# A change to a kernel

A Trainium2 kernel in raw Bass. Each change is traced through the code before it is run; then its result is given, and at the end why.

## The kernel

This version passes the check below. Parts that the changes do not touch are left out, as marked.

~~~python
from contextlib import ExitStack
import concourse.bass as bass
from concourse import mybir
ALU = mybir.AluOpType
ACT = mybir.ActivationFunctionType
AX = mybir.AxisListType
F32 = mybir.dt.float32
F16 = mybir.dt.float16
I32 = mybir.dt.int32
P = 128
LN_EPS = 1e-5
BN_EPS = 1e-5
# ... lines 13 to 15 left out
QUAD = 4
BPS = 2 * QUAD
STEPS = 10
GN = STEPS * BPS * W
# ... lines 20 to 23 left out
    def link(ins):
        count[0] += 1
        ins.then_inc(sem, 1)
        eng.wait_ge(sem, count[0])
# ... lines 28 to 34 left out
def gnn_moe_kernel(nc, x, src, dst, eps, gw1, gb1, gw2, gb2, gamma, beta, rw, rb, ew1, eb1, ew2, eb2, out):
    N, D = x.shape
    E = src.shape[0]
    H = gw1.shape[1]
    NE, _, EH = ew1.shape
    T = ceil_div(N, P)
# ... lines 41 to 44 left out
    GROUPS = ceil_div(N, GN)
    NP = GROUPS * GN
    BLOCKS = NP // W
    BC = ceil_div(BLOCKS, P)
    Z = T * W
    ZP = Z + 1
    CHUNKS = (N + NE * (P - 1)) // P
# ... lines 52 to 55 left out
    by_expert = nc.dram_tensor("by_expert", [CHUNKS * P, D], F32, kind="Internal").ap()
    slots_out = nc.dram_tensor("slots_out", [CHUNKS * P, D], F32, kind="Internal").ap()
    top = ExitStack()
    def sb(name, shape, dt, ctx=top):
        return ctx.enter_context(nc.sbuf_tensor(name, shape, dt))
    def psum(name, shape, dt, ctx):
        return ctx.enter_context(nc.psum_tensor(name, shape, dt))
    def sem(name, ctx):
        return ctx.enter_context(nc.semaphore(name))
    with top:
        ident = sb("ident", [P, P], F32)
        ones16 = sb("ones16", [P, P], F16)
        xt = sb("xt", [P, T, D], F32)
        xs = sb("xs", [P, T, D], F32)
# ... lines 70 to 96 left out
        dve, act_, pe_, pool_ = nc.vector, nc.scalar, nc.tensor, nc.gpsimd
# ... lines 98 to 103 left out
        def turn_row(c, turned_ps):
            for i in range(2):
                last = pe_.transpose(turned_ps[:, i, c * P:(c + 1) * P], rowsf[:, c, i, :], ident[:])
            return last
        def unpack_rows(link, c0, c1, counted=None):
# ... lines 109 to 125 left out
        BATCH = 4
        batches = [(t, min(BATCH, T - t)) for t in range(0, T, BATCH)]
        def turn_self(pe, i, selfT, self_turned, self_kept):
            t0, n = batches[i]
            if i >= 1:
                pe.wait_ge(self_kept, KD * i)
            for k in range(KD):
                for j in range(n):
                    last = pe_.transpose(selfT[:, k, j * P:(j + 1) * P], xs[:, t0 + j, k * P:(k + 1) * P], ident[:])
            last.then_inc(self_turned, 1)
        def keep_self(act, i, selfT, self_turned, self_kept):
            t0, n = batches[i]
            act.wait_ge(self_turned, i + 1)
            for k in range(KD):
                act_.activation(hT[:, k, t0 * P:(t0 + n) * P], selfT[:, k, 0:n * P], ACT.Copy,
                                scale=selfw[:]).then_inc(self_kept, 1)
        class Pass:
            def __init__(self, tag, ctx):
# ... lines 144 to 150 left out
                self.s_oh, self.s_built, self.s_at, self.s_ax, self.s_h = self.sems
            def onehots(self, vec, step, u, wait):
                if wait:
                    vec.wait_ge(self.s_built, step - 1)
                for to, n, vals in ((self.zoh, ZP, z2), (self.soh, P, slo2)):
                    dve.tensor_tensor(
# ... lines 157 to 160 left out
                        ALU.is_equal).then_inc(self.s_oh, 1)
            def add(self, vec, g):
                vec.wait_ge(self.s_ax, g + 1)
                for k in range(KD):
                    cols = hT[:, k, g * GN:(g + 1) * GN]
                    dve.scalar_tensor_tensor(out=cols, in0=self.h_ps[:, g % 2, k, 0:GN], scalar=1.0 / XSCALE,
                                             in1=cols, op0=ALU.mult, op1=ALU.add).then_inc(self.s_h, 1)
            def vector_group(self, vec, g, self_kept=None):
                self.onehots(vec, g * STEPS, 0, g > 0)
                self.onehots(vec, g * STEPS + 1, 1, g > 0)
                if g == 2 and self_kept is not None:
                    vec.wait_ge(self_kept, KD * len(batches))
                if g >= 2:
                    self.add(vec, g - 2)
                with vec.Fori(1, STEPS // 2) as i:
                    self.onehots(vec, i * 2 + g * STEPS, 0, True)
                    self.onehots(vec, i * 2 + g * STEPS + 1, 1, True)
            def build(self, pe, step, u, wait):
                pe.wait_ge(self.s_oh, 2 * step + 2)
                if wait:
                    pe.wait_ge(self.s_at, 2 * step - 2)
                for b in range(BPS):
                    last = pe_.matmul(self.build_ps[:, u, b // QUAD, (b % QUAD) * ZP:(b % QUAD + 1) * ZP],
                                      self.soh[:, u, b, :], self.zoh[:, u, b, :], start=True, stop=True)
                last.then_inc(self.s_built, 1)
            def sums(self, g, t, start, stop):
                for k in range(KD):
                    for part in range(2):
                        last = pe_.matmul(
                            self.h_ps[:, g % 2, k, 0:GN],
                            xhl[:, bass.ds(t, 1), part, k * P:(k + 1) * P].rearrange("p a b -> p (a b)"),
# ... lines 192 to 198 stand in the diff
                    if g >= 1:
                        if u == 0:
                            if first:
                                pe.wait_ge(self.s_at, 2 * STEPS * g)
                            if first and g >= 3:
                                pe.wait_ge(self.s_h, KD * (g - 2))
                            if g == 1 and split_ready is not None:
# ... lines 206 to 211 stand in the diff
                self.pair(pe, g, 0, True, False, split_ready)
                with pe.Fori(1, STEPS // 2 - 1) as i:
                    self.pair(pe, g, i, False, False, split_ready)
                self.pair(pe, g, STEPS // 2 - 1, False, True, split_ready)
            def keep(self, act, g, i, u):
                act.wait_ge(self.s_built, g * STEPS + 2 * i + u + 1)
                for q in range(2):
                    to = self.at[:, g % 2, :, bass.ds((2 * i + u) * BPS * W + q * QUAD * W, QUAD * W)]
                    fr = self.build_ps[:, u, q, 0:QUAD * ZP].rearrange("p (b z) -> p b z", z=ZP)[:, :, 0:Z]
                    act_.activation(to.rearrange("p t (b r) -> p b t r", r=W),
                                    fr.rearrange("p b (t r) -> p b t r", r=W), ACT.Copy).then_inc(self.s_at, 1)
            def scalar_group(self, act, g):
                if g >= 2:
                    act.wait_ge(self.s_ax, g - 1)
                with act.Fori(0, STEPS // 2) as i:
                    self.keep(act, g, i, 0)
                    self.keep(act, g, i, 1)
        with ExitStack() as ctx:
            headi = sb("headi", [EPART, 1], I32, ctx)
# ... lines 231 to 247 left out
            one = Pass("", ctx)
# ... lines 249 to 267 left out
            s_turnedk = sem("turned_rows_kept", ctx)
# ... lines 269 to 275 left out
            s_xs = sem("xs_ready", ctx)
            s_hi = sem("hi_ready", ctx)
            s_lo = sem("lo_ready", ctx)
            s_selfw = sem("self_weight_ready", ctx)
            s_selfT = sem("self_turned", ctx)
            s_self = sem("self_kept", ctx)
# ... lines 282 to 284 left out
            def _(sp):
# ... lines 286 to 294 left out
                sp.dma_start(xt[0:LAST, T - 1, :], x[(T - 1) * P:N, :]).then_inc(s_x[XG - 1], 16)
                sp.dma_start(epsT[:], eps.rearrange("(a b) -> a b", a=1).broadcast_to([P, 1])).then_inc(s_eps, 16)
# ... lines 297 to 306 left out
                ):
                    sp.dma_start(sbuf, dram, allow_slow_non_contiguous=True).then_inc(s_w, 16)
                sp.wait_ge(s_w, 16 * 9)
            @block.gpsimd
            def _(pool):
# ... lines 312 to 314 left out
                pool_.memset(ones16[:], 1.0).then_inc(s_const, 1)
                pool_.memset(xt[:, T - 1, :], 0.0).then_inc(s_tail, 1)
# ... lines 317 to 329 left out
                pool_.memset(ones32[:], 1.0).then_inc(s_late, 1)
# ... lines 331 to 333 left out
                for i in range(XG):
                    pool.wait_ge(s_hi, i + 1)
                    t, n = i * XT, XT
                    pool_.tensor_tensor(xhl[:, t:t + n, 1, :], xs[:, t:t + n, :], xhl[:, t:t + n, 0, :],
                                        ALU.subtract).then_inc(s_lo, 1)
            @block.tensor
            def _(pe):
                pe.wait_ge(s_hb, 1)
                pe.wait_ge(s_const, 3)
                for c in range(BC):
                    last = pe_.matmul(counts_ps[:, c:c + 1], heads_below[:, c * P:(c + 1) * P],
                                      ones16[0:EPART, 0:1], start=True, stop=True)
                last.then_inc(s_hc, 1)
                pe.wait_ge(s_late, 3)
                for c in range(BC):
# ... lines 349 to 360 stand in the diff
                pe.wait_ge(s_found, 1)
                pe.wait_ge(one.s_at, 2 * STEPS * GROUPS)
                pe_.matmul(one.build_ps[0:1, 0, 0, 0:1], foundp[:], ones32[:], start=True, stop=True)\
                   .then_inc(s_sum, 1)
                one.tensor_group(pe, GROUPS)
            @block.scalar
            def _(act):
                def keep_row(c):
# ... lines 369 to 371 left out
                    s = slice(c * P, (c + 1) * P)
                    act_.activation(dstT[:, s], turned_ps[:, 0, s], ACT.Copy).then_inc(s_turnedk, 1)
                    act_.activation(srcT[:, s], turned_ps[:, 1, s], ACT.Copy).then_inc(s_turnedk, 1)
# ... lines 375 to 377 left out
                for g in range(XG):
                    if g + 1 < BC:
                        keep_row(g + 1)
                    act.wait_ge(s_xs, (g + 1) * XT)
                    act_.activation(xhl[:, g * XT:(g + 1) * XT, 0, :], xs[:, g * XT:(g + 1) * XT, :],
# ... lines 383 to 391 stand in the diff
                link = chained(vec, s_dve)
                def group_stats(g):
                    vec.wait_ge(s_x[g], 16 if g < XG - 1 else 32)
                    for t in range(g * XT, (g + 1) * XT):
                        dve.bn_stats(stats[:, t, :], xt[:, t, :]).then_inc(s_stats, 1)
# ... lines 397 to 399 left out
                dve.tensor_scalar(heads_below[:], thr[0:EPART, :], head[:], None, ALU.is_gt).then_inc(s_hb, 1)
                vec.wait_ge(s_hc, 1)
                link(dve.tensor_scalar(line[:], counts_ps[:, 0:BC], -1.0, 0.0, ALU.add, ALU.max))
                dve.tensor_copy(linei[:], line[:]).then_inc(s_line, 1)
                group_stats(0)
                for c in range(BC):
                    vec.wait_ge(s_lines[c], 16)
                    dve.tensor_scalar(junk[:, c, :], lines[:, c, :], thrc[:, c:c + 1], 0.0, ALU.is_lt, ALU.add,
                                      accum_out=below[:, c:c + 1]).then_inc(s_cnt, 1)
                    vec.wait_ge(s_cnt, c + 1)
                    link(dve.scalar_tensor_tensor(out=start[:, c:c + 1], in0=line[:, c:c + 1], scalar=float(EK),
                                                  in1=below[:, c:c + 1], op0=ALU.mult, op1=ALU.add))
# ... lines 412 to 416 left out
                for t in range(T):
                    last = dve.bn_aggr(mv[:, t, :], stats[:, t, :])
                link(last)
                dve.tensor_scalar(var[:], mv[:, :, 1], LN_EPS, None, ALU.add).then_inc(s_var, 1)
                vec.wait_ge(s_eps, 16)
                dve.tensor_scalar(selfw[:], epsT[:], 1.0, 1.0 / XSCALE, ALU.add, ALU.mult).then_inc(s_selfw, 1)
# ... lines 423 to 425 left out
                def layernorm(a, b):
                    for t in range(a, b):
                        dve.tensor_scalar(xs[:, t, :], xt[:, t, :], mv[:, t, 0:1], rstd[:, t:t + 1],
                                          ALU.subtract, ALU.mult).then_inc(s_xs, 1)
                layernorm(0, T)
                vec.wait_ge(s_turnedk, 2)
# ... lines 432 to 435 left out
                vec.wait_ge(s_turnedk, 2 * ahead)
                unpack_rows(link, 1, ahead)
                one.vector_group(vec, 1, s_self)
                vec.wait_ge(s_turnedk, 2 * BC)
                unpack_rows(link, ahead, BC)
                dve.tensor_reduce(foundp[:], found[:], AX.X, ALU.add).then_inc(s_found, 1)
# ... lines 442 to 444 left out
                dve.tensor_copy(total[:], one.build_ps[0:1, 0, 0, 0:1]).then_inc(s_totalled, 1)
# ... lines 446 to 452 left out
        with nc.If(everything != E):
            nc.all_engine_barrier()
            with ExitStack() as ctx:
                selfT = psum("selfT_again", [P, KD, 512], F32, ctx)
                s_selfT = sem("self_turned_again", ctx)
                s_self = sem("self_kept_again", ctx)
# ... lines 459 to 477 left out
            with nc.Fori(0, ceil_div(E, P)) as i:
                with ExitStack() as ctx:
# ... lines 480 to 483 left out
                    with nc.Block() as block:
# ... lines 485 to 490 left out
                        def _(pe):
                            pe.wait_ge(s_rowsf, 1)
                            for c in range(BC):
                                last = turn_row(c, turned_ps)
# ... lines 495 to 535 left out
        with ExitStack() as ctx:
# ... lines 537 to 571 left out
            def _(pe):
                def up(g, wait):
                    for m in range(KH):
                        if wait:
                            pe.wait_ge(s_relu, (g - 1) * KH + m + 1)
                        for k in range(KD):
                            last = pe_.matmul(up_ps[:, m, 0:GN], w1[:, k, m * P:(m + 1) * P],
                                              hT[:, k, bass.ds(g * GN, GN)], start=(k == 0), stop=(k == KD - 1))
                        last.then_inc(s_up, 1)
                def down(g, u, wait):
                    if wait:
                        pe.wait_ge(s_kept, (g - 1) * KD)
                    for f in range(KD):
                        for m in range(KH):
                            if f == 0:
                                pe.wait_ge(s_relu, g * KH + m + 1)
                            last = pe_.matmul(down_ps[:, u, f, 0:GN], w2[:, m, f * P:(f + 1) * P],
# ... lines 589 to 618 left out
            def _(vec):
                def keep(g, u, n):
                    for f in range(KD):
                        vec.wait_ge(s_down, g * KD + f + 1)
                        dve.tensor_scalar(hT[:, f, bass.ds(g * GN, GN)], down_ps[:, u, f, 0:GN], b2[:, f:f + 1],
                                          None, ALU.add).then_inc(s_kept, 1)
                    for f in range(KD):
                        vec.wait_ge(s_kept, g * KD + f + 1)
                        dve.bn_stats(bstats[:, f, bass.ds(g, 1), :].rearrange("p a b -> p (a b)"),
                                     hT[:, f, bass.ds(g * GN, n)]).then_inc(s_stat, 1)
# ... lines 629 to 633 left out
        onehot = sb("onehot", [P, T, NE], F16)
        row = sb("row", [P, T], I32)
        expert = sb("expert", [1, CHUNKS], I32)
        LB = 5
        NB = T // LB
        BN_ = LB * P
        HB = BN_ // 2
        with ExitStack() as ctx:
# ... lines 642 to 651 left out
            rstd2 = sb("rstd2", [P, T], F32, ctx)
            tmp2 = sb("tmp2", [P, T], F32, ctx)
            xT = sb("xT", [P, 2, KD, BN_], F32, ctx)
# ... lines 655 to 693 stand in the diff
            s_rootB = sem("bn_root", ctx)
            s_scale = sem("bn_scale", ctx)
# ... lines 696 to 709 left out
            s_oh = sem("onehot_ready", ctx)
            s_bef = sem("before_ready", ctx)
            s_rank = sem("ranks_done", ctx)
            s_new = sem("new_pages_known", ctx)
# ... lines 714 to 719 stand in the diff
            block = ctx.enter_context(nc.Block())
# ... lines 721 to 727 stand in the diff
                    pool_.iota(to, pattern, base=base, channel_multiplier=mult,
                               allow_small_or_imprecise_dtypes=True).then_inc(s_c, 1)
                pool_.affine_select(out=valid[:], in_=ones16[:, 0:NE], compare_op=ALU.is_gt, fill=0.0, base=LAST,
                                    pattern=[[0, NE]], channel_multiplier=-1).then_inc(s_c, 1)
                pool_.affine_select(out=upper[:], in_=ones16[:], compare_op=ALU.is_gt, fill=0.0, base=0,
# ... lines 733 to 742 stand in the diff
                    pool.wait_ge(s_oh, b + 1)
                    for t in range(b * LB, (b + 1) * LB):
                        pool.wait_ge(s_bef, t + 1)
                        pool_.tensor_tensor(before[:, t + 1, :], before[:, t, :], onehot[:, t, :],
                                            ALU.add).then_inc(s_bef, 1)
                def dispatch(b):
                    pool.wait_ge(s_row, b + 1)
                    for t in range(b * LB, (b + 1) * LB):
                        n = P if t < T - 1 else LAST
                        pool_.indirect_dma_start(
                            by_expert, bass.IndirectOffsetOnAxis(ap=row[0:n, t:t + 1], axis=0),
# ... lines 754 to 760 stand in the diff
                def turn_y(b):
                    pe.wait_ge(s_bn, KD * (b + 1))
                    for t in range(b * LB, (b + 1) * LB):
                        if t >= 2:
                            pe.wait_ge(s_x1, t - 1)
                        for k in range(KD):
                            last = pe_.transpose(y_ps[:, t % 2, k * P:(k + 1) * P], hT[:, k, t * P:(t + 1) * P],
                                                 ident[:])
                        last.then_inc(s_yT, 1)
                def turn_x(b):
                    for t in range(b * LB, (b + 1) * LB):
                        pe.wait_ge(s_xn, t + 1)
                        if t >= 2:
                            pe.wait_ge(s_xTk, t - 1)
                        for k in range(KD):
                            last = pe_.transpose(x_ps[:, t % 2, k * P:(k + 1) * P], xs[:, t, k * P:(k + 1) * P],
                                                 ident[:])
                        last.then_inc(s_xT, 1)
                def logits(b):
# ... lines 780 to 782 left out
                    for i in range(2):
                        for k in range(KD):
                            last = pe_.matmul(l_ps[:, i, 0:HB], rwT[:, k, :], xT[:, b % 2, k, i * HB:(i + 1) * HB],
                                              start=(k == 0), stop=(k == KD - 1))
                    last.then_inc(s_l, 1)
                def turn_logits(b):
                    pe.wait_ge(s_lk, b + 1)
                    if b >= 1:
                        pe.wait_ge(s_oh, b)
                    for j in range(LB):
                        last = pe_.transpose(lt_ps[:, j * NE:(j + 1) * NE], lT[:, b % 2, j * P:(j + 1) * P],
                                             ident[0:NE, 0:NE])
                    last.then_inc(s_lT, 1)
                def rank(b):
                    pe.wait_ge(s_bef, (b + 1) * LB + 1)
# ... lines 798 to 837 stand in the diff
                act_.activation(rootB[:], varB[:], ACT.Sqrt).then_inc(s_rootB, 1)
                act.wait_ge(s_scale, 1)
                def apply_bn(b):
                    for k in range(KD):
                        cols = hT[:, k, b * BN_:(b + 1) * BN_]
# ... lines 843 to 848 left out
                def normalise(b):
                    act.wait_ge(s_r2, b + 1)
                    for t in range(b * LB, (b + 1) * LB):
                        act_.activation(xs[:, t, :], xt[:, t, :], ACT.Identity, bias=nmr2[:, t:t + 1],
# ... lines 853 to 861 left out
                def keep_logits(b):
                    act.wait_ge(s_l, b + 1)
                    if b >= 2:
                        act.wait_ge(s_lT, b - 1)
                    act_.activation(lT[:, b % 2, :].rearrange("p (i n) -> p i n", i=2), l_ps[:, :, 0:HB],
                                    ACT.Identity, bias=rbT[:]).then_inc(s_lk, 1)
# ... lines 868 to 871 left out
                normalise(0)
                for b in range(NB):
# ... lines 874 to 881 stand in the diff
            def _(vec):
                link = chained(vec, s_dve)
                for k in range(KD):
                    last = dve.bn_aggr(mvB[:, k, :], bstats[:, k, :, :].rearrange("p g s -> p (g s)"))
                link(last)
                dve.tensor_scalar(varB[:], mvB[:, :, 1], BN_EPS, None, ALU.add).then_inc(s_varB, 1)
                vec.wait_ge(s_rootB, 1)
                rsqrt(link, dve, scaleB[:], rootB[:], varB[:], tmpB[:])
                link(dve.tensor_tensor(scaleB[:], scaleB[:], gam[:], ALU.mult))
                link(dve.tensor_tensor(tmpB[:], mvB[:, :, 0], scaleB[:], ALU.mult))
                dve.tensor_tensor(shiftB[:], bet[:], tmpB[:], ALU.subtract).then_inc(s_scale, 1)
                def residual(b):
                    for t in range(b * LB, (b + 1) * LB):
                        vec.wait_ge(s_yT, t + 1)
                        dve.tensor_tensor(xt[:, t, :], xt[:, t, :], y_ps[:, t % 2, 0:D], ALU.add)\
                           .then_inc(s_x1, 1)
                        if t > b * LB:
                            vec.wait_ge(s_x1, t)
                            dve.bn_stats(st2[:, t - 1, :], xt[:, t - 1, :]).then_inc(s_st2, 1)
                    t = (b + 1) * LB - 1
                    vec.wait_ge(s_x1, t + 1)
                    dve.bn_stats(st2[:, t, :], xt[:, t, :]).then_inc(s_st2, 1)
# ... lines 904 to 907 left out
                    ts = slice(b * LB, (b + 1) * LB)
                    dve.tensor_scalar(var2[:, ts], mv2[:, ts, 1], LN_EPS, None, ALU.add).then_inc(s_var2, 1)
                def rstd_of(b):
                    ts = slice(b * LB, (b + 1) * LB)
                    vec.wait_ge(s_root2, b + 1)
                    rsqrt(link, dve, rstd2[:, ts], root2[:, ts], var2[:, ts], tmp2[:, ts])
                    dve.scalar_tensor_tensor(out=nmr2[:, ts], in0=mv2[:, ts, 0], scalar=-1.0, in1=rstd2[:, ts],
                                             op0=ALU.mult, op1=ALU.mult).then_inc(s_r2, 1)
# ... lines 916 to 997 stand in the diff
        SLOTS = 2 * HALF
        WS = 4
        RC = CHUNKS // SLOTS
        assert CHUNKS % SLOTS == 0
        page_bound = [((b + 1) * BN_ + NE * (P - 1)) // P for b in range(NB)]
        with ExitStack() as ctx:
# ... lines 1004 to 1016 left out
            s_u = sem("expert_up", ctx)
            s_uk = sem("expert_relu", ctx)
# ... lines 1019 to 1027 stand in the diff
                halves = ceil_div(page_bound[b], HALF)
                pool.wait_ge(s_st[0], 16 * ceil_div(halves, 2))
                pool.wait_ge(s_st[1], 16 * (halves // 2))
                for t in range(b * LB, (b + 1) * LB):
                    n = P if t < T - 1 else LAST
# ... lines 1033 to 1052 stand in the diff
                    return dram.rearrange("(q p) d -> p q d", p=P)[:, bass.ds(r * SLOTS + h * HALF, HALF), :]
                def load(r, h, later):
                    if later:
                        sp.wait_ge(s_t, r * SLOTS + (h + 1) * HALF - SLOTS)
                    sp.dma_start(xg[:, h * HALF:(h + 1) * HALF, :], pages_of(by_expert, r, h))\
                      .then_inc(s_in[h], 16)
                def store(r, h):
                    sp.wait_ge(s_dk, r * SLOTS + (h + 1) * HALF)
                    sp.dma_start(pages_of(slots_out, r, h), og[:, h * HALF:(h + 1) * HALF, :])\
# ... lines 1062 to 1064 left out
                with sp.Fori(0, RC - 1) as r:
                    load(r + 1, 0, True)
                    store(r, 0)
                    load(r + 1, 1, True)
# ... lines 1069 to 1079 stand in the diff
                    if i % HALF == 0:
                        pe.wait_ge(s_in[i // HALF], (c - i) * (16 // SLOTS) + 16)
                    if later or i >= 2:
                        pe.wait_ge(s_tk, c - 1)
                    for k in range(KD):
                        last = pe_.transpose(t_ps[:, i % 2, k * P:(k + 1) * P],
                                             xg[:, i, :].rearrange("p (d k) -> p k d", k=KD)[:, k, :], ident[:])
                    last.then_inc(s_t, 1)
                def up(c, i, later):
# ... lines 1089 to 1092 left out
                    for k in range(KD):
                        last = pe_.matmul(u_ps[0:EH, i % 2, 0:P], wc[:, i % WS, k * EH:(k + 1) * EH],
                                          xgT[:, i % 2, k, :], start=(k == 0), stop=(k == KD - 1))
                    last.then_inc(s_u, 1)
                def down(c, i, later):
# ... lines 1098 to 1144 left out
            def _(vec):
# ... lines 1146 to 1154 left out
                def keep(c, i, later):
                    vec.wait_ge(s_d, c + 1)
                    if later and i % HALF == 0:
                        vec.wait_ge(s_st[i // HALF], (c - i) * (16 // SLOTS))
                    dve.tensor_scalar(og[:, i, :], d_ps[:, i % 2, 0:D], 0.0, None, ALU.max).then_inc(s_dk, 1)
                for i in range(SLOTS):
# ... lines 1161 to 1163 left out
                    if i >= 2:
                        keep(i - 2, i - 2, False)
                with vec.Fori(1, RC) as r:
                    c = r * SLOTS
                    for i in range(SLOTS):
                        if i % WS == 0:
                            es_ = experts_of(r * (SLOTS // WS) + i // WS)
                        fetch(es_[i % WS], c + i, i, True)
# ... lines 1172 to 1180 stand in the diff
def kernel(**inputs):
    import numpy as _np
    import concourse.bacc as _bacc
# ... lines 1184 to 1195 left out
~~~

## The check

Each version is built for the chip and then run in the instruction-level simulator with its race detector on. The run must end, and the outputs must be finite and agree with the reference within bounds. A version can fail by a data race, a semaphore race, a deadlock, NaN or inf, wrong values, a read of memory that it has not written, or a refusal by the build. The simulator fills memory that was never written with NaN and refuses most reads of bytes that still belong to an earlier tile.

## Change 1, to the kernel above

~~~diff
--- before.py
+++ after.py
@@ -192,7 +192,7 @@
                             self.at[:, g % 2, bass.ds(t, 1), :].rearrange("p a b -> p (a b)"),
                             start=start and part == 0, stop=stop and part == 1, skip_group_check=True)
                 return last
-            def pair(self, pe, g, i, first, final, split_ready=None):
+            def pair(self, pe, g, i, first, final, split_ready=None, between=None):
                 for u in range(2):
                     if g < GROUPS:
                         self.build(pe, g * STEPS + 2 * i + u, u, not (g == 0 and first))
@@ -206,6 +206,8 @@
                                 pe.wait_ge(split_ready, i + 1)
                         for j in range(3 * u, 3 + 2 * u):
                             last = self.sums(g - 1, i * TPP + j, first and j == 0, final and j == TPP - 1)
+                    if between is not None:
+                        between(2 * i + u)
                 if g >= 1 and final:
                     last.then_inc(self.s_ax, 1)
             def tensor_group(self, pe, g, split_ready=None):
@@ -349,12 +351,12 @@
                     pe.wait_ge(s_rowsf, c + 1)
                     turn_row(c, turned_ps).then_inc(s_turned, 1)
                 one.tensor_group(pe, 0)
-                for i, (t, n) in enumerate(batches):
-                    pe.wait_ge(s_xs, t + n)
-                    if i == 0:
-                        pe.wait_ge(s_turnedk, 2 * BC)
-                    turn_self(pe, i, selfT, s_selfT, s_self)
-                one.tensor_group(pe, 1, s_lo)
+                pe.wait_ge(s_turnedk, 2 * BC)
+                def between(step):
+                    if step < len(batches):
+                        turn_self(pe, step, selfT, s_selfT, s_self)
+                for i in range(STEPS // 2):
+                    one.pair(pe, 1, i, i == 0, i == STEPS // 2 - 1, s_lo, between)
                 pe.wait_ge(s_self, KD * len(batches))
                 for g in range(2, GROUPS):
                     one.tensor_group(pe, g)
@@ -383,9 +385,11 @@
                                     ACT.Copy).then_inc(s_hi, 1)
                 one.scalar_group(act, 0)
                 act.wait_ge(s_selfw, 1)
-                for i in range(len(batches)):
-                    keep_self(act, i, selfT, s_selfT, s_self)
-                for g in range(1, GROUPS):
+                for step in range(STEPS):
+                    one.keep(act, 1, step // 2, step % 2)
+                    if step < len(batches):
+                        keep_self(act, step, selfT, s_selfT, s_self)
+                for g in range(2, GROUPS):
                     one.scalar_group(act, g)
             @block.vector
             def _(vec):
@@ -655,39 +659,42 @@
             lT = sb("lT", [NE, 2, BN_], F32, ctx)
             lmax = sb("lmax", [P, LB], F32, ctx)
             is_max = sb("is_max", [P, LB, NE], F32, ctx)
-            first = sb("first", [P, T], F32, ctx)
-            iota32 = sb("iota32", [P, NE], F32, ctx)
+            lfirst = sb("lfirst", [P, LB], F32, ctx)
+            down32 = sb("down32", [P, NE], F32, ctx)
             valid = sb("valid", [P, NE], F16, ctx)
             upper = sb("upper", [P, P], F16, ctx)
             before = sb("before", [P, T + 1, NE], F16, ctx)
-            ranked = sb("ranked", [P, LB, NE], F32, ctx)
-            beyond = sb("beyond", [P, LB, NE], F32, ctx)
+            picked = sb("picked", [P, 3, LB, NE], F32, ctx)
+            per_token = sb("per_token", [P, 3, LB], F32, ctx)
+            beyond = sb("beyond", [P, LB], F32, ctx)
             nmr2 = sb("nmr2", [P, T], F32, ctx)
             page_id = sb("page_id", [NE, CHUNKS], F32, ctx)
-            owned = sb("owned", [NE, 2, CHUNKS], F32, ctx)
+            first_new = sb("first_new", [NE, NB], F32, ctx)
+            new_end = sb("new_end", [NE, NB], F32, ctx)
+            from_first = sb("from_first", [NE, NB, CHUNKS], F32, ctx)
+            to_end = sb("to_end", [NE, NB, CHUNKS], F32, ctx)
+            owned = sb("owned", [NE, CHUNKS], F32, ctx)
             eid = sb("eid", [NE, 1], F32, ctx)
-            ci = sb("ci", [NE, 1], I32, ctx)
+            full_at = sb("full_at", [NE, T + 1], F32, ctx)
+            full = sb("full", [NE, T + 1], F32, ctx)
             pages = sb("pages", [NE, NB + 1], F32, ctx)
             new = sb("new", [NE, NB], F32, ctx)
-            new_end = sb("new_end", [NE, NB], F32, ctx)
             new_shift = sb("new_shift", [NE, NB], F32, ctx)
             moved = sb("moved", [NE, NB], F32, ctx)
             shifts = sb("shifts", [NE, NB + 1, 3], F32, ctx)
-            shift_diag = sb("shift_diag", [NE, 3, NE], F32, ctx)
-            shift_all = sb("shift_all", [P, 3 * NE], F32, ctx)
-            rowf = sb("rowf", [P, LB], F32, ctx)
+            shift_diag = sb("shift_diag", [NE, 3, NE], F16, ctx)
             upper32 = sb("upper32", [NE, NE], F32, ctx)
-            ones_e = sb("ones_e", [NE, P], F32, ctx)
+            ones_e = sb("ones_e", [NE, NE], F32, ctx)
+            page_e = sb("page_e", [NE, P], F16, ctx)
             y_ps = psum("y_ps", [P, 2, 512], F32, ctx)
             x_ps = psum("x_ps", [P, 2, 512], F32, ctx)
             l_ps = psum("l_ps", [NE, 2, 512], F32, ctx)
             lt_ps = psum("lt_ps", [P, 512], F32, ctx)
             m_ps = psum("m_ps", [P, 512], F32, ctx)
-            rank_ps = m_ps[:, 0:LB * NE]
-            shift_ps = m_ps[:, 256:256 + 3 * NE]
-            count_ps = m_ps[0:NE, 384:385]
-            page_ps = m_ps[0:NE, 388:389]
-            expert_ps = m_ps[0:1, 392:392 + CHUNKS]
+            pick_ps = m_ps[:, 0:3 * LB * NE].rearrange("p (a t e) -> p a t e", a=3, e=NE)
+            count_ps = m_ps[0:NE, 480:481]
+            page_ps = m_ps[0:NE, 484:485]
+            expert_ps = m_ps[0:1, 0:CHUNKS]
             s_c = sem("router_constants", ctx)
             s_dve = sem("bn_chain", ctx)
             s_varB = sem("bn_var", ctx)
@@ -714,6 +721,7 @@
             s_first = sem("first_new_page_done", ctx)
             s_shift = sem("shifts_ready", ctx)
             s_shiftb = sem("shifts_broadcast", ctx)
+            s_owned = sem("owned_ready", ctx)
             s_exp = sem("experts_done", ctx)
             s_row = sem("rows_ready", ctx)
             s_disp = sem("dispatched", ctx)
@@ -721,7 +729,8 @@
             @block.gpsimd
             def _(pool):
                 for to, pattern, base, mult in (
-                    (iota32[:], [[1, NE]], 0, 0),
+                    (down32[:], [[-1, NE]], NE, 0),
+                    (full_at[:], [[P, T + 1]], 0, 0),
                     (page_id[:], [[1, CHUNKS]], 0, 0),
                     (eid[:], [[0, 1]], 0, 1),
                 ):
@@ -733,10 +742,10 @@
                                     pattern=[[1, P]], channel_multiplier=-1).then_inc(s_c, 1)
                 pool_.memset(ones_e[:], 1.0).then_inc(s_c, 1)
                 pool_.memset(pages[:, 0:1], 0.0).then_inc(s_c, 1)
-                pool_.memset(shifts[:, 0, 1:2], 0.0).then_inc(s_c, 1)
-                pool_.memset(owned[:, 0, :], 0.0).then_inc(s_c, 1)
-                pool.wait_ge(s_c, 9)
-                pool_.affine_select(out=upper32[:], in_=ones_e[:, 0:NE], compare_op=ALU.is_gt, fill=0.0,
+                pool_.memset(shifts[:, 0, 0:1], 0.0).then_inc(s_c, 1)
+                pool_.memset(page_e[:], float(P)).then_inc(s_c, 1)
+                pool.wait_ge(s_c, 10)
+                pool_.affine_select(out=upper32[:], in_=ones_e[:], compare_op=ALU.is_gt, fill=0.0,
                                     base=0, pattern=[[1, NE]], channel_multiplier=-1).then_inc(s_c, 1)
                 pool_.memset(before[:, 0, :], 0.0).then_inc(s_bef, 1)
                 def count(b):
@@ -754,7 +763,9 @@
                             xs[0:n, t, :], None).then_inc(s_disp, 16)
                 for b in range(NB):
                     count(b)
-                    dispatch(b)
+                    if b >= 1:
+                        dispatch(b - 1)
+                dispatch(NB - 1)
                 pool.wait_ge(s_disp, 16 * T)
             @block.tensor
             def _(pe):
@@ -798,40 +809,44 @@
                     if b >= 1:
                         pe.wait_ge(s_row, b)
                     ts = slice(b * LB, (b + 1) * LB)
-                    pe_.matmul(rank_ps, upper[:], onehot[:, ts, :].rearrange("p t e -> p (t e)"), start=True,
-                               stop=False)
-                    pe_.matmul(rank_ps, ones16[:], before[:, ts, :].rearrange("p t e -> p (t e)"), start=False,
-                               stop=True)
-                    pe_.matmul(count_ps, before[:, (b + 1) * LB, :], ones16[:, 0:1], start=True, stop=True)\
-                       .then_inc(s_rank, 1)
+                    r = pick_ps[:, 0]
+                    pe_.matmul(r, upper[:], onehot[:, ts, :], start=True, stop=False, skip_group_check=True)
+                    pe_.matmul(r, ones16[:], before[:, ts, :], start=False, stop=False, skip_group_check=True)
+                    pe_.matmul(count_ps, before[:, (b + 1) * LB, :], ones16[:, 0:1], start=True, stop=True,
+                               skip_group_check=True).then_inc(s_rank, 1)
                 def first_new_page(b):
                     pe.wait_ge(s_new, b + 1)
-                    pe_.matmul(page_ps, ones_e[:, 0:NE], pages[:, b:b + 1], start=True, stop=False)
-                    pe_.matmul(page_ps, upper32[:], new[:, b:b + 1], start=False, stop=True).then_inc(s_first, 1)
+                    pe_.matmul(page_ps, ones_e[:], pages[:, b:b + 1], start=True, stop=False, skip_group_check=True)
+                    pe_.matmul(page_ps, upper32[:], new[:, b:b + 1], start=False, stop=True,
+                               skip_group_check=True).then_inc(s_first, 1)
                 def broadcast_shifts(b):
                     pe.wait_ge(s_shift, b + 1)
-                    pe_.matmul(shift_ps, ones_e[:], shift_diag[:].rearrange("e a f -> e (a f)"), start=True,
-                               stop=True).then_inc(s_shiftb, 1)
-                pe.wait_ge(s_c, 10)
+                    for i in range(3):
+                        last = pe_.matmul(pick_ps[:, i], page_e[:],
+                                          shift_diag[:, i, :].unsqueeze(1).broadcast_to([NE, LB, NE]),
+                                          start=(i > 0), stop=True, skip_group_check=True)
+                    last.then_inc(s_shiftb, 1)
+                pe.wait_ge(s_c, 11)
                 turn_y(0)
                 turn_y(1)
                 for b in range(NB):
-                    turn_x(b)
                     if b >= 1:
                         rank(b - 1)
+                    turn_x(b)
                     logits(b)
                     if b >= 1:
                         first_new_page(b - 1)
+                        broadcast_shifts(b - 1)
                     turn_logits(b)
-                    if b >= 1:
-                        broadcast_shifts(b - 1)
                     if b + 2 < NB:
                         turn_y(b + 2)
                 rank(NB - 1)
                 first_new_page(NB - 1)
                 broadcast_shifts(NB - 1)
                 pe.wait_ge(s_row, NB)
-                pe_.matmul(expert_ps, eid[:], owned[:, 0, :], start=True, stop=True).then_inc(s_exp, 1)
+                pe.wait_ge(s_owned, 1)
+                pe_.matmul(expert_ps, eid[:], owned[:], start=True, stop=True, skip_group_check=True)\
+                   .then_inc(s_exp, 1)
             @block.scalar
             def _(act):
                 act.wait_ge(s_varB, 1)
@@ -874,8 +889,9 @@
                     keep_x(b)
                     if b + 1 < NB:
                         root(b + 1)
+                    keep_logits(b)
+                    if b + 1 < NB:
                         normalise(b + 1)
-                    keep_logits(b)
                     if b + 3 < NB:
                         apply_bn(b + 3)
             @block.vector
@@ -916,82 +932,76 @@
                 def choose(b):
                     vec.wait_ge(s_lT, b + 1)
                     lg = lt_ps[:, 0:LB * NE].rearrange("p (t e) -> p t e", e=NE)
-                    iota = iota32[:].unsqueeze(1).broadcast_to([P, LB, NE])
-                    fs = first[:, b * LB:(b + 1) * LB]
+                    down = down32[:].unsqueeze(1).broadcast_to([P, LB, NE])
                     link(dve.tensor_reduce(lmax[:], lg, AX.X, ALU.max))
                     link(dve.tensor_tensor(is_max[:], lg, lmax[:].unsqueeze(2).broadcast_to([P, LB, NE]),
                                            ALU.is_ge))
-                    link(dve.scalar_tensor_tensor(out=is_max[:], in0=is_max[:], scalar=-float(NE), in1=iota,
-                                                  op0=ALU.mult, op1=ALU.add))
-                    link(dve.tensor_reduce(fs, is_max[:], AX.X, ALU.min))
-                    link(dve.tensor_scalar(fs, fs, float(NE), None, ALU.add))
-                    oh = onehot[:, b * LB:(b + 1) * LB, :]
+                    link(dve.tensor_tensor(is_max[:], is_max[:], down, ALU.mult))
+                    link(dve.tensor_reduce(lfirst[:], is_max[:], AX.X, ALU.max))
+                    hits = dve.tensor_tensor(onehot[:, b * LB:(b + 1) * LB, :], down,
+                                             lfirst[:].unsqueeze(2).broadcast_to([P, LB, NE]), ALU.is_equal)
                     if b < NB - 1:
-                        dve.tensor_tensor(oh, iota, fs.unsqueeze(2).broadcast_to([P, LB, NE]),
-                                          ALU.is_equal).then_inc(s_oh, 1)
+                        hits.then_inc(s_oh, 1)
                     else:
-                        link(dve.tensor_tensor(oh, iota, fs.unsqueeze(2).broadcast_to([P, LB, NE]),
-                                               ALU.is_equal))
+                        link(hits)
                         dve.tensor_tensor(onehot[:, T - 1, :], onehot[:, T - 1, :], valid[:],
                                           ALU.mult).then_inc(s_oh, 1)
                 def new_pages(b):
                     vec.wait_ge(s_rank, b + 1)
-                    link(dve.tensor_scalar(ci[:], count_ps, float(P - 1), None, ALU.add))
-                    link(dve.tensor_scalar(ci[:], ci[:], P.bit_length() - 1, None, ALU.arith_shift_right))
-                    link(dve.tensor_copy(pages[:, b + 1:b + 2], ci[:]))
+                    link(dve.tensor_scalar(full[:], full_at[:], count_ps, 0.0, ALU.is_lt, ALU.add,
+                                           accum_out=pages[:, b + 1:b + 2]))
                     dve.tensor_tensor(new[:, b:b + 1], pages[:, b + 1:b + 2], pages[:, b:b + 1],
                                       ALU.subtract).then_inc(s_new, 1)
                 def shifts_of(b):
                     vec.wait_ge(s_first, b + 1)
-                    had, got = pages[:, b:b + 1], new[:, b:b + 1]
-                    link(dve.tensor_scalar(shifts[:, b, 0:1], had, float(P), None, ALU.mult))
-                    link(dve.tensor_scalar(new_shift[:, b:b + 1], page_ps, had, float(P), ALU.subtract, ALU.mult))
-                    link(dve.tensor_tensor(shifts[:, b, 2:3], new_shift[:, b:b + 1], shifts[:, b, 1:2],
-                                           ALU.subtract))
-                    if b >= 1:
-                        vec.wait_ge(s_shiftb, b)
-                    link(dve.tensor_tensor(shift_diag[:], ident[0:NE, 0:NE].unsqueeze(1).broadcast_to([NE, 3, NE]),
-                                           shifts[:, b, :].unsqueeze(2).broadcast_to([NE, 3, NE]), ALU.mult))
-                    link(dve.tensor_tensor(new_end[:, b:b + 1], page_ps, got, ALU.add))
-                    link(dve.scalar_tensor_tensor(out=owned[:, 1, :], in0=page_id[:], scalar=new_end[:, b:b + 1],
-                                                  in1=owned[:, 0, :], op0=ALU.is_ge, op1=ALU.subtract))
-                    link(dve.scalar_tensor_tensor(out=owned[:, 0, :], in0=page_id[:], scalar=page_ps,
-                                                  in1=owned[:, 1, :], op0=ALU.is_ge, op1=ALU.subtract))
-                    link(dve.scalar_tensor_tensor(out=moved[:, b:b + 1], in0=got, scalar=0.0,
-                                                  in1=shifts[:, b, 2:3], op0=ALU.is_gt, op1=ALU.mult))
-                    dve.tensor_tensor(shifts[:, b + 1, 1:2], shifts[:, b, 1:2], moved[:, b:b + 1],
-                                      ALU.add).then_inc(s_shift, 1)
-                    vec.wait_ge(s_shift, b + 1)
+                    old, limit, change = (shifts[:, b, i:i + 1] for i in range(3))
+                    link(dve.tensor_tensor(new_shift[:, b:b + 1], page_ps, pages[:, b:b + 1], ALU.subtract))
+                    link(dve.tensor_tensor(limit, old, pages[:, b:b + 1], ALU.add))
+                    link(dve.tensor_tensor(change, new_shift[:, b:b + 1], old, ALU.subtract))
+                    dve.tensor_tensor(shift_diag[:], ident[0:NE, 0:NE].unsqueeze(1).broadcast_to([NE, 3, NE]),
+                                      shifts[:, b, :].unsqueeze(2).broadcast_to([NE, 3, NE]), ALU.mult)\
+                       .then_inc(s_shift, 1)
+                    link(dve.scalar_tensor_tensor(out=moved[:, b:b + 1], in0=new[:, b:b + 1], scalar=0.0,
+                                                  in1=change, op0=ALU.is_gt, op1=ALU.mult))
+                    link(dve.tensor_tensor(shifts[:, b + 1, 0:1], old, moved[:, b:b + 1], ALU.add))
                 def place(b):
                     vec.wait_ge(s_shiftb, b + 1)
                     ts = slice(b * LB, (b + 1) * LB)
-                    rank = rank_ps.rearrange("p (t e) -> p t e", e=NE)
-                    def shift(i):
-                        return shift_all[:, i * NE:(i + 1) * NE].unsqueeze(1).broadcast_to([P, LB, NE])
-                    link(dve.tensor_copy(shift_all[:], shift_ps))
-                    link(dve.tensor_tensor(ranked[:], rank, shift(1), ALU.add))
-                    link(dve.tensor_tensor(beyond[:], rank, shift(0), ALU.is_ge))
-                    link(dve.tensor_tensor(beyond[:], beyond[:], shift(2), ALU.mult))
-                    link(dve.tensor_tensor(ranked[:], ranked[:], beyond[:], ALU.add))
-                    link(dve.tensor_tensor(ranked[:], ranked[:], onehot[:, ts, :], ALU.mult))
-                    link(dve.tensor_reduce(rowf[:], ranked[:], AX.X, ALU.add))
-                    dve.tensor_copy(row[:, ts], rowf[:]).then_inc(s_row, 1)
-                vec.wait_ge(s_c, 10)
+                    link(dve.tensor_tensor(picked[:], pick_ps, onehot[:, ts, :].unsqueeze(1)
+                                           .broadcast_to([P, 3, LB, NE]), ALU.mult))
+                    link(dve.tensor_reduce(per_token[:], picked[:], AX.X, ALU.add))
+                    shifted, limit, change = (per_token[:, i, :] for i in range(3))
+                    link(dve.tensor_tensor(beyond[:], shifted, limit, ALU.is_ge))
+                    link(dve.tensor_tensor(beyond[:], beyond[:], change, ALU.mult))
+                    dve.tensor_tensor(row[:, ts], shifted, beyond[:], ALU.add).then_inc(s_row, 1)
+                vec.wait_ge(s_c, 11)
                 residual(0)
                 rstd_of(0)
                 for b in range(NB):
                     if b + 1 < NB:
                         residual(b + 1)
+                    if b >= 1:
+                        new_pages(b - 1)
+                    if b + 1 < NB:
                         rstd_of(b + 1)
                     if b >= 1:
-                        new_pages(b - 1)
+                        shifts_of(b - 1)
                     choose(b)
                     if b >= 1:
-                        shifts_of(b - 1)
                         place(b - 1)
                 new_pages(NB - 1)
                 shifts_of(NB - 1)
                 place(NB - 1)
+                link(dve.tensor_tensor(first_new[:], new_shift[:], pages[:, 0:NB], ALU.add))
+                link(dve.tensor_tensor(new_end[:], first_new[:], new[:], ALU.add))
+                page = page_id[:].unsqueeze(1).broadcast_to([NE, NB, CHUNKS])
+                link(dve.tensor_tensor(from_first[:], page, first_new[:].unsqueeze(2)
+                                       .broadcast_to([NE, NB, CHUNKS]), ALU.is_ge))
+                link(dve.tensor_tensor(to_end[:], page, new_end[:].unsqueeze(2).broadcast_to([NE, NB, CHUNKS]),
+                                       ALU.is_lt))
+                link(dve.tensor_tensor(from_first[:], from_first[:], to_end[:], ALU.mult))
+                dve.tensor_reduce(owned[:], from_first[:].rearrange("e b q -> e q b"), AX.X, ALU.add)\
+                   .then_inc(s_owned, 1)
                 vec.wait_ge(s_exp, 1)
                 dve.tensor_copy(expert[:], expert_ps)
         HALF = 4
@@ -1019,9 +1029,9 @@
             s_d = sem("expert_down", ctx)
             s_dk = sem("expert_kept", ctx)
             s_one = sem("ones_row", ctx)
-            s_taken = [sem(f"tokens_taken{b}", ctx) for b in range(NB)]
+            s_taken = [sem(f"tokens_taken{b}", ctx) for b in range(NB - 1)]
+            s_last = [sem(f"last_tokens_taken{j}", ctx) for j in range(LB)]
             s_add = sem("added", ctx)
-            s_o_pool = sem("stored_early", ctx)
             s_o = sem("stored", ctx)
             block = ctx.enter_context(nc.Block())
             def take_batch(pool, b):
@@ -1033,20 +1043,16 @@
                     pool_.indirect_dma_start(
                         xs[0:n, t, :], None, slots_out[0:min(halves * HALF, CHUNKS) * P, :],
                         bass.IndirectOffsetOnAxis(ap=row[0:n, t:t + 1], axis=0)
-                    ).then_inc(s_taken[b], 16)
+                    ).then_inc(s_taken[b] if b < NB - 1 else s_last[t - b * LB], 16)
             @block.gpsimd
             def _(pool):
                 pool_.memset(hg[EH:EH + 1], 1.0).then_inc(s_one, 1)
                 for b in range(NB):
                     take_batch(pool, b)
-                    if b < NB - 1:
-                        ts = slice(b * LB, (b + 1) * LB)
-                        pool.wait_ge(s_taken[b], 16 * LB)
-                        pool_.tensor_tensor(xt[:, ts, :], xt[:, ts, :], xs[:, ts, :], ALU.add).then_inc(s_add, 1)
-                        pool.wait_ge(s_add, b + 1)
-                        pool.dma_start(out[b * BN_:(b + 1) * BN_, :].rearrange("(t p) d -> p t d", p=P),
-                                       xt[:, ts, :]).then_inc(s_o_pool, 16)
-                pool.wait_ge(s_o_pool, 16 * (NB - 1))
+                for b in range(NB - 1):
+                    pool.wait_ge(s_taken[b], 16 * LB)
+                for s in s_last:
+                    pool.wait_ge(s, 16)
             @block.sync
             def _(sp):
                 def pages_of(dram, r, h):
@@ -1069,11 +1075,15 @@
                     store(r, 1)
                 store(RC - 1, 0)
                 store(RC - 1, 1)
+                for b in range(NB - 1):
+                    sp.wait_ge(s_add, b + 1)
+                    sp.dma_start(out[b * BN_:(b + 1) * BN_, :].rearrange("(t p) d -> p t d", p=P),
+                                 xt[:, b * LB:(b + 1) * LB, :]).then_inc(s_o, 16)
                 for t in range(T - LB, T):
                     n = P if t < T - 1 else LAST
                     sp.wait_ge(s_add, t - (T - LB) + NB)
                     sp.dma_start(out[t * P:t * P + n, :], xt[0:n, t, :]).then_inc(s_o, 16)
-                sp.wait_ge(s_o, 16 * LB)
+                sp.wait_ge(s_o, 16 * (NB - 1 + LB))
             @block.tensor
             def _(pe):
                 def turn(c, i, later):
@@ -1172,9 +1182,13 @@
                         keep(c + i - 2, (i - 2) % SLOTS, i >= 2)
                 keep(CHUNKS - 2, SLOTS - 2, True)
                 keep(CHUNKS - 1, SLOTS - 1, True)
-                vec.wait_ge(s_taken[NB - 1], 16 * LB)
+                for b in range(NB - 1):
+                    vec.wait_ge(s_taken[b], 16 * LB)
+                    ts = slice(b * LB, (b + 1) * LB)
+                    dve.tensor_tensor(xt[:, ts, :], xt[:, ts, :], xs[:, ts, :], ALU.add).then_inc(s_add, 1)
                 for t in range(T - LB, T):
                     n = P if t < T - 1 else LAST
+                    vec.wait_ge(s_last[t - (T - LB)], 16)
                     dve.tensor_tensor(xt[0:n, t, :], xt[0:n, t, :], xs[0:n, t, :], ALU.add).then_inc(s_add, 1)
 _INS = ["x", "src", "dst", "L0_gnn_eps", "L0_gnn_W1", "L0_gnn_b1", "L0_gnn_W2", "L0_gnn_b2", "L0_gnn_gamma",
         "L0_gnn_beta", "L0_ffn_router_w", "L0_ffn_router_b", "L0_ffn_W1", "L0_ffn_b1", "L0_ffn_W2", "L0_ffn_b2"]
~~~

### Trace

1. Hunks in order.
- `pair` gains `between`, called after each `u`.
- Tensor, first block: the `turn_self` loop moves into group 1's pairs; `pe.wait_ge(s_xs, t + n)` is removed; `s_turnedk` stays.
- Scalar: `keep_self` interleaves with `one.keep(act, 1, ...)`.
- Router buffers: `shift_diag` and `page_e` are F16; `m_ps` is re-cut into `pick_ps` (0:3·LB·NE), `count_ps` 480, `page_ps` 484, `expert_ps` 0:CHUNKS; new `s_owned`.
- Pool constants: one more iota, `s_c` counts 10 and 11; `dispatch` is delayed a batch.
- Tensor router: `rank`, `first_new_page`, `broadcast_shifts` rewritten on `m_ps` and reordered.
- Scalar: `keep_logits(b)` before `normalise(b + 1)`.
- Vector: `choose`, `new_pages`, `shifts_of`, `place`, `owned` rewritten and reordered.
- Tail: `s_last` per tile; adds move to vector, stores to sync.

2. Removed `s_xs` wait. Can `turn_self` read `xs` before `layernorm` writes it? `layernorm(0, T)` stands on the vector queue before `one.vector_group(vec, 1, s_self)`, which builds the onehots for group 1. `between(0)` follows `build` of step 10, which waits `s_oh >= 22`, incremented after all of `layernorm`. The Trainium skill, page "PSUM — Partial Sum Buffer", states that the VectorE queue is strict FIFO. There is a second chain: `sums` waits `split_ready` (`s_lo >= i + 1`), pool waits `s_hi`, and scalar waits `s_xs >= (g + 1) * XT`. `TPP` and `XT` are left out; with `XT = 5`, pair i covers tiles below 5(i+1). Step 2i+1 needs tiles below 8i+8, which is 8 for i = 0, beyond 5. The `s_lo` chain alone falls short, so the cover rests on `s_oh`.

3. Interleaving on tensor and scalar. Tensor at step s: `build` waits `s_at >= 2·step − 2`; at s = 0, `sums` waits `s_at >= 20` (group 0 kept); `turn_self(s)` waits `self_kept >= KD·s`. Scalar at step s: `keep` waits `s_built >= 11 + s`, then `keep_self(s)` waits `self_turned >= s + 1`. At s = 1: build 11 waits `s_at >= 20`, met; `turn_self(1)` needs `keep_self(0)`, which needs build 10 and turn 0, both issued earlier. No cycle forms. `pe.wait_ge(s_self, KD * len(batches))` needs `len(batches) <= 10`, that is T <= 40; N is not printed. Replacing `scalar_group(act, 1)` drops no wait, since its wait is under `g >= 2`.

4. `s_c` count. The old code has three iotas, two selects and four memsets, giving 9, then `upper32` gives 10. The new code has four iotas, giving 10 and then 11, which matches `pool.wait_ge(s_c, 10)` and both waits for 11.

5. Layout of `m_ps`. It is [P, 512] fp32, 2 KiB per partition, one bank. The 480 offset fits NE = 32: `pick_ps[:, 0]` is columns 0–159, `[:, 1]` 160–319, `[:, 2]` 320–479, `count_ps` 480 and `page_ps` 484, the last two on partitions 0–31, quadrant 0.

6. Accumulation flags for one batch b, in tensor order.
- `matmul(r, upper, onehot, start=True)` clears the bank's bits on all four quadrants, writes columns 0–159 and sets their bits.
- `matmul(r, ones16, before, start=False, stop=False)` adds; rank is complete and the group is left open.
- `matmul(count_ps, ..., start=True)` writes partitions 0–31. The same PSUM page states that a first matmul clears the written-bits of the whole 2 KiB bank on the quadrants it writes, and that a later matmul without the flag overwrites where the bit is clear. Bits of columns 0–159 on quadrant 0 are now clear.
- `matmul(page_ps, ones_e, ..., start=True)` clears quadrant 0 again.
- `broadcast_shifts`, i = 0: `start=(i > 0)` is False, output `pick_ps[:, 0]` on 128 partitions, meant to add P·`old` onto the rank. On partitions 32–127 the bit is set and it adds. On partitions 0–31 the bit is clear and it overwrites.

Does any matmul set those bits again in between? `turn_x`, `logits` write `x_ps` and `l_ps`, other banks. None does. In the old code `rank_ps` was closed before these clears and `shift_ps` had its own `start=True`.

7. Consequence. For b = 0, `old` is 0 by `memset(shifts[:, 0, 0:1], 0.0)`, so `shifted` = 0 for tokens on partitions 0–31. `limit` = P·(0 + 0) = 0, so `beyond` = `change` = P·`new_shift`. Every such token of expert e gets the first row of e's first new page. For later b, `shifted` = P·`old`; with `pages[b] > 0` it lies below `limit` and row = P·`old`, where `old` = first new page − earlier pages of e. That lies between 0 and CHUNKS·P, so indices stay in bounds. A quarter of the tokens collide on a few rows.

8. What is read afterwards. Duplicate scatter indices leave one writer's data, and separate `indirect_dma_start` calls on `s_disp` can hit the same `by_expert` row; whether the detector tracks indexed rows the Trainium skill does not say. Matmul rows stay per token, and each gathered row index was written by some token. The outputs for colliding tokens are finite and wrong.

9. Races on the `m_ps` bank, met earlier if present. Can tensor write while vector reads?
- `rank(b)` waits `s_row >= b`; `place(b − 1)` increments it after its linked read of `pick_ps`.
- `new_pages` reads `count_ps` after `s_rank`, linked, then `s_new`; `first_new_page` waits on it.
- `shifts_of` reads `page_ps` in its first linked line only, before `s_shift`; `broadcast_shifts` waits on `s_shift`.
- `expert_ps` is written after `s_row >= NB`.
Each pair has a semaphore between them.

10. SBUF reuse on vector. `shift_diag` lost `wait_ge(s_shiftb, b)`, but `place(b − 1)` waits `s_shiftb >= b` earlier in the queue. `new` is written with `s_new` and read in `shifts_of` after `s_first`, which follows it. `shifts[:, b]` is read by the unlinked `shift_diag` line and never rewritten. `per_token` and `beyond` are read by the unlinked last line of `place(b)` and rewritten in `place(b + 1)` after `s_shiftb >= b + 2`, which follows `rank(b + 1)` and `s_row >= b + 1`. `lfirst` is rewritten after `s_lT`, whose producer waits `s_oh >= b`.

11. Deadlock in the router order, trip b = 1. Tensor `rank(0)` needs `s_bef >= 6`, from `count(0)` after `choose(0)`, done in trip 0. Vector: `residual(2)` needs `turn_y(2)` from trip 0; `new_pages(0)` needs `rank(0)`; `rstd_of(2)` needs scalar `root(2)`, behind `keep_x(1)` and `turn_x(1)`; `shifts_of(0)` needs `logits(1)` and `first_new_page(0)`; `choose(1)` needs `turn_logits(1)`, behind `s_shift >= 1`, already raised. Pool `count(1)` precedes `dispatch(0)`. The chain advances.

12. Operands. `count_ps` serves as a pointer scalar in PSUM, which is not counted as a tensor input. `pick_ps` is the only PSUM tensor input in `place`. F16 holds small page counts exactly. The zero-step moving operand and `accum_out` with `op1=ALU.add` depend on the builder; the latter form appears in the first block.

13. Tail. `s_add` comes from vector alone: NB − 1 batch adds, then LB tile adds, matching `b + 1` and `t − (T − LB) + NB`. Each `s_last[j]` has one DMA. `s_o` totals 16·(NB − 1 + LB).

14. Weighing. The cleared bits of step 6 strike on every schedule, and the simulator follows the written-bits. Expected result: finite wrong values. Lesser possibilities are a race report on the removed `s_xs` wait or on duplicate rows, and a build refusal of a new operand.

Verdict before the run: it gives wrong values (chance of passing: 4 in 100).

### Result

The version failed with a data race.

~~~text
RaceCondition: Single-core race (core 0)
WRITE(by_expert) without proper synchronization with prior op WRITE(by_expert) that updates dispatched to 16, but this WRITE only waited on dispatched >= 0. Both are SDMA packets (numbered per (queue, engine) ring, over the whole run, in the order their producers registered them): prior is packet #15 on SWDGE queue 0 (qPoolDynamic) engine 3; current is packet #16 on SWDGE queue 0 (qPoolDynamic) engine 0: different SDMA engines of one queue, and nothing but a waited semaphore orders packets across engines. Remedy: wait the earlier DMA's semaphore before issuing the later one, or keep every pack [cut]
Prior Instruction I-7870 :  PL DMACopy out=[dt.float32@by_expert_set:[[256, 7168], [1, 256]]] in=[dt.float32@xs_set:[[6400, 128], [1, 256]], dt.int32@row_set:[[25, 128], [1, 1]], R[Pool_last_index_7868]] queue=qPoolDynamic mode=Copy oob_is_err=True cce_op=AluOpType.bypass single_packet=False ant_dge_precooked=False  update:S[dispatched]+=16
Current Instruction I-7873 :  PL DMACopy out=[dt.float32@by_expert_set:[[256, 7168], [1, 256]]] in=[dt.float32@xs_set+256:[[6400, 128], [1, 256]], dt.int32@row_set+1:[[25, 128], [1, 1]], R[Pool_last_index_7871]] queue=qPoolDynamic mode=Copy oob_is_err=True cce_op=AluOpType.bypass single_packet=False ant_dge_precooked=False  update:S[dispatched]+=16
~~~

## Trying a fix

Steps 6 to 8 found it: the `count_ps` and `page_ps` starts make partitions 0–31 lose their rank, so rows repeat. I-7870 scatters tile 0, I-7873 tile 1; both write a repeated `by_expert` row, waiting only on `dispatched >= 0`. The message is cut in its remedy.

~~~diff
--- before.py
+++ after.py
@@ -813,9 +813,9 @@
                     pe_.matmul(r, upper[:], onehot[:, ts, :], start=True, stop=False, skip_group_check=True)
                     pe_.matmul(r, ones16[:], before[:, ts, :], start=False, stop=False, skip_group_check=True)
-                    pe_.matmul(count_ps, before[:, (b + 1) * LB, :], ones16[:, 0:1], start=True, stop=True,
+                    pe_.matmul(count_ps, before[:, (b + 1) * LB, :], ones16[:, 0:1], start=False, stop=True,
                                skip_group_check=True).then_inc(s_rank, 1)
                 def first_new_page(b):
                     pe.wait_ge(s_new, b + 1)
-                    pe_.matmul(page_ps, ones_e[:], pages[:, b:b + 1], start=True, stop=False, skip_group_check=True)
+                    pe_.matmul(page_ps, ones_e[:], pages[:, b:b + 1], start=False, stop=False, skip_group_check=True)
                     pe_.matmul(page_ps, upper32[:], new[:, b:b + 1], start=False, stop=True,
                                skip_group_check=True).then_inc(s_first, 1)
~~~

The first matmul of `rank(b)` clears the whole bank, so columns 480 and 484 are clear: `count_ps` and the first `page_ps` matmul overwrite, and the second adds. The rank's bits survive until `broadcast_shifts` adds to them; its later starts clear only bits no longer needed. Distinct rows then remove the scatter collision. Semaphore counts and space do not change. A hidden fault in the unreached tail is the main risk, and it looks small. Chance of passing: 88 in 100.

The patched version passed the check.

The pass confirms that clearing came from the two extra starts: with `start=False` on them, rows are distinct and the scatters run without a wait. The patch cures the fault, adds no wait and gives up nothing of the change. The two edits ran only together, so neither is proven alone, and the patched version was not run on a chip. `count_ps` and `page_ps` now depend on the `start=True` of `rank(b)`.

## Why change 1 failed

The Trainium skill, page "PSUM — Partial Sum Buffer", gives the deciding rule: a first matmul clears the written-bits of its whole bank on the quadrants it writes, so an open group there loses its sum at its next write. Before the change the rank group was closed by then, and distinct rows protected the scatters. A chip would be harmed (not run): the overwrite is silent, and separate scatters have no order without a semaphore wait.

The trace in hindsight. Steps 6 and 7 found the cause. Step 8 saw that "separate `indirect_dma_start` calls on `s_disp` can hit the same `by_expert` row" but left open whether the detector tracks indexed rows, and step 14 ranked a race report among "Lesser possibilities". The run shows that it does track them. The printed `dispatch` has `pool.wait_ge(s_row, b + 1)` and no `s_disp` wait inside the loop over t, so repeated rows are reported before outputs are compared. With the NE = 32 of step 5, batch 0 puts 5 × 32 = 160 tokens on at most 32 rows, one per expert. Two tiles share a row as soon as both send a token on partitions 0–31 to the same expert.

Step 2 accepted the removal of the `s_xs` wait and step 14 kept a possible report on it. The wait is also absent from the patched version, which passed, so no fault was reported there. Step 2 was wrong only in saying that the cover rests on `s_oh`. In group 1's first pair, `pe.wait_ge(self.s_at, 2 * STEPS * g)` stands before `turn_self(0)` and needs group 0's keeps, and scalar issues those after its loop of `act.wait_ge(s_xs, (g + 1) * XT)` over all of `range(XG)`. If `XG * XT` is `T` (both are set in left-out lines), that chain covers every tile too.

To carry over. When a change leaves a matmul group open in a PSUM bank, check every `start=True` matmul into the same bank and quadrant before the next accumulating write. When the corrupted value becomes a scatter index, check first whether DMAs with no semaphore wait between them now write the same DRAM row.
